# A change to a kernel

A Trainium2 kernel in Tile. Each change is traced through the code before it is run; then its result is given, and at the end why.

## The reference

~~~python
import numpy as np
import jax
import jax.numpy as jnp
def _softmax(x, axis=-1):
    return jax.nn.softmax(x, axis=axis)
def _gelu(x):
    return jax.nn.gelu(x, approximate=True)
def _silu(x):
    return jax.nn.silu(x)
def _sigmoid(x):
    return jax.nn.sigmoid(x)
def _layernorm(x, axis=-1, eps=1e-05):
    m = jnp.mean(x, axis=axis, keepdims=True)
    v = jnp.var(x, axis=axis, keepdims=True)
    return (x - m) / jnp.sqrt(v + eps)
def _scatter_add(tgt, idx, src, axis=0):
    return tgt.at[idx].add(src)
def _segment_sum(src, seg, n):
    return jax.ops.segment_sum(src, seg, n)
kernel_name = 'mk_adaln_d1_jaxref_r4_f4c4b8'
def setup_inputs(seed: int=0):
    np.random.seed(seed)
    _w = jnp.asarray
    def _L0_attn_setup():
        import jax, jax.numpy as jnp
        import numpy as np
        B, N, D_IN, D_OUT, H = (2, 512, 256, 256, 16)
        HEAD_DIM = D_OUT // H
        key = jax.random.key(seed)
        ks = jax.random.split(key, 8)
        s = 0.02
        return {'x': jax.random.normal(ks[0], (B, N, D_IN), dtype=jnp.float32), 'Wq': jax.random.normal(ks[1], (D_IN, D_OUT), dtype=jnp.float32) * s, 'Wk': jax.random.normal(ks[2], (D_IN, D_OUT), dtype=jnp.float32) * s, 'Wv': jax.random.normal(ks[3], (D_IN, D_OUT), dtype=jnp.float32) * s, 'Wo': jax.random.normal(ks[4], (D_OUT, D_OUT), dtype=jnp.float32) * s, 'bo': jnp.zeros((D_OUT,), dtype=jnp.float32), 'w': jax.random.uniform(ks[5], (H,), dtype=jnp.float32), 'v': jax.random.uniform(ks[6], (H,), dtype=jnp.float32)}
    _L0_attn_in = _L0_attn_setup()
    def _L0_ffn_setup():
        import jax, jax.numpy as jnp
        import numpy as np
        B, S, D = (4, 1024, 256)
        DD = 4 * D
        N_EXPERTS = 8
        CAPACITY = 1.0
        LN_EPS = 1e-05
        key = jax.random.key(seed)
        ks = jax.random.split(key, 8)
        s1 = 1.0 / np.sqrt(D)
        s2 = 1.0 / np.sqrt(DD)
        return {'x': jax.random.normal(ks[0], (B, S, D), jnp.float32), 'gate_w': jax.random.normal(ks[1], (N_EXPERTS, D), jnp.float32) * 0.02, 'ln_w': jnp.ones((D,), jnp.float32), 'ln_b': jnp.zeros((D,), jnp.float32), 'fc1s': jax.random.normal(ks[2], (N_EXPERTS, DD, D), jnp.float32) * s1, 'b1s': jax.random.normal(ks[3], (N_EXPERTS, DD), jnp.float32) * s1, 'fc2s': jax.random.normal(ks[4], (N_EXPERTS, D, DD), jnp.float32) * s2, 'b2s': jax.random.normal(ks[5], (N_EXPERTS, D), jnp.float32) * s2}
    _L0_ffn_in = _L0_ffn_setup()
    _L0_c = _w((lambda *s: np.random.randn(*s).astype(np.float32) * 0.05)(2, 256))
    _L0_wmod = _w((lambda *s: np.random.randn(*s).astype(np.float32) * 0.05)(256, 6 * 256) * 256 ** (-0.5))
    _d = {'L0_attn_x': _L0_attn_in['x'], 'L0_attn_Wq': _L0_attn_in['Wq'], 'L0_attn_Wk': _L0_attn_in['Wk'], 'L0_attn_Wv': _L0_attn_in['Wv'], 'L0_attn_Wo': _L0_attn_in['Wo'], 'L0_attn_bo': _L0_attn_in['bo'], 'L0_attn_w': _L0_attn_in['w'], 'L0_attn_v': _L0_attn_in['v'], 'L0_ffn_gate_w': _L0_ffn_in['gate_w'], 'L0_ffn_ln_w': _L0_ffn_in['ln_w'], 'L0_ffn_ln_b': _L0_ffn_in['ln_b'], 'L0_ffn_fc1s': _L0_ffn_in['fc1s'], 'L0_ffn_b1s': _L0_ffn_in['b1s'], 'L0_ffn_fc2s': _L0_ffn_in['fc2s'], 'L0_ffn_b2s': _L0_ffn_in['b2s'], 'L0_c': _L0_c, 'L0_wmod': _L0_wmod}
    _x0 = _d['L0_attn_x']
    _d['L0_attn_x'] = jax.random.normal(jax.random.fold_in(jax.random.key(seed), 1), (2, 2048, 256), dtype=_x0.dtype)
    del _x0
    return _d
def reference(L0_attn_x, L0_attn_Wq, L0_attn_Wk, L0_attn_Wv, L0_attn_Wo, L0_attn_bo, L0_attn_w, L0_attn_v, L0_ffn_gate_w, L0_ffn_ln_w, L0_ffn_ln_b, L0_ffn_fc1s, L0_ffn_b1s, L0_ffn_fc2s, L0_ffn_b2s, L0_c, L0_wmod):
    def _L0_attn_ref(x, Wq, Wk, Wv, Wo, bo, w, v):
        import jax, jax.numpy as jnp
        import numpy as np
        B, N, D_IN, D_OUT, H = (2, 512, 256, 256, 16)
        HEAD_DIM = D_OUT // H
        b, n, _ = x.shape
        h = w.shape[0]
        hd = Wq.shape[1] // h
        def proj(W):
            return (x @ W).reshape(b, n, h, hd).transpose(0, 2, 1, 3)
        q, k, val = (proj(Wq), proj(Wk), proj(Wv))
        pos = jnp.arange(n)
        R = jnp.abs(pos[:, None] - pos[None, :]).astype(x.dtype)
        wv = w[:, None, None]
        vv = v[:, None, None]
        R_hat = (1.0 + jnp.exp(vv)) / (1.0 + jnp.exp(vv - wv * R))
        scores = jax.nn.relu(jnp.einsum('bhqd,bhkd->bhqk', q, k)) * R_hat[None]
        causal = jnp.triu(jnp.ones((n, n), dtype=bool), k=1)
        scores = jnp.where(causal[None, None], -jnp.inf, scores)
        attn = jax.nn.softmax(scores / np.sqrt(hd).astype(x.dtype), axis=-1)
        ctx = jnp.einsum('bhqk,bhkd->bhqd', attn, val)
        ctx = ctx.transpose(0, 2, 1, 3).reshape(b, n, h * hd)
        return ctx @ Wo + bo
    def _L0_ffn_ref(x, gate_w, ln_w, ln_b, fc1s, b1s, fc2s, b2s):
        import jax, jax.numpy as jnp
        import numpy as np
        B, S, D = (4, 1024, 256)
        DD = 4 * D
        N_EXPERTS = 8
        CAPACITY = 1.0
        LN_EPS = 1e-05
        og_shape = x.shape
        d = og_shape[-1]
        xf = x.reshape(-1, d)
        bs = xf.shape[0]
        n = gate_w.shape[0]
        k = int(bs * CAPACITY) // n
        scores = jax.nn.softmax(xf @ gate_w.T, axis=-1)
        vals, idx = jax.lax.top_k(scores.T, k)
        kept_w = vals.T
        kept_idx = idx.T
        flat_idx = kept_idx.reshape(-1)
        y = xf[flat_idx].reshape(k, n, d)
        mu = y.mean(-1, keepdims=True)
        var = ((y - mu) ** 2).mean(-1, keepdims=True)
        y = (y - mu) * jax.lax.rsqrt(var + LN_EPS) * ln_w + ln_b
        h = jnp.einsum('knd,nfd->knf', y, fc1s) + b1s
        h = jax.nn.gelu(h, approximate=True)
        out = jnp.einsum('knf,ndf->knd', h, fc2s) + b2s
        out = out * kept_w[..., None]
        xf = xf.at[flat_idx].add(out.reshape(k * n, d))
        return xf.reshape(og_shape)
    x = L0_attn_x
    mod = (_silu(L0_c) @ L0_wmod).reshape(L0_c.shape[0], 6, 1, -1)
    sa, ca, ga, sb, cb, gb = (mod[:, 0], mod[:, 1], mod[:, 2], mod[:, 3], mod[:, 4], mod[:, 5])
    ga = (2 * (ga >= 0) - 1) * jnp.maximum(jnp.abs(ga), 0.25)
    gb = (2 * (gb >= 0) - 1) * jnp.maximum(jnp.abs(gb), 0.25)
    h = _layernorm(x, axis=-1) * (1 + ca) + sa
    x = x + ga * _L0_attn_ref(h, L0_attn_Wq, L0_attn_Wk, L0_attn_Wv, L0_attn_Wo, L0_attn_bo, L0_attn_w, L0_attn_v)
    h = _layernorm(x, axis=-1) * (1 + cb) + sb
    x = x + gb * _L0_ffn_ref(h, L0_ffn_gate_w, L0_ffn_ln_w, L0_ffn_ln_b, L0_ffn_fc1s, L0_ffn_b1s, L0_ffn_fc2s, L0_ffn_b2s)
    return x
_drawn_inputs = setup_inputs
def setup_inputs(seed=0):
    import zlib
    import numpy as np
    out = dict(_drawn_inputs(seed))
    spreads = {'L0_attn_bo': (0.0, 0.322), 'L0_ffn_ln_w': (1.0, 0.6), 'L0_ffn_ln_b': (0.0, 2.0)}
    factors = {'L0_attn_Wq': 8.0,
     'L0_attn_Wk': 8.0,
     'L0_attn_Wv': 8.0,
     'L0_attn_Wo': 8.0,
     'L0_attn_w': 8.0,
     'L0_attn_v': 8.0,
     'L0_ffn_b1s': 49.429,
     'L0_ffn_b2s': 64.0}
    for name, (base, spread) in spreads.items():
        noise = np.random.default_rng([zlib.crc32(name.encode()), seed]).standard_normal(out[name].shape)
        drawn = base * np.exp(spread * noise) if base else spread * noise
        out[name] = jnp.asarray(drawn.astype(out[name].dtype))
    for name, factor in factors.items():
        out[name] = (out[name] * factor).astype(out[name].dtype)
    return out
~~~

## The kernel

This version passes the check below. Parts that the changes do not touch are left out, as marked.

~~~python
from contextlib import ExitStack
import concourse.bass as bass
import concourse.tile as tile
from concourse import mybir
from concourse.bass import ds, ts
from concourse.masks import make_identity
from concourse._compat import with_exitstack
FP = mybir.dt.float32
BF = mybir.dt.bfloat16
HP = mybir.dt.float16
I32 = mybir.dt.int32
AF = mybir.ActivationFunctionType
ALU = mybir.AluOpType
AX = mybir.AxisListType
PSUM = bass.MemoryType.PSUM
DRAM = bass.MemoryType.DRAM
P = 128
B = 2
N = 2048
D = 256
H = 16
HD = D // H
RG = 4
HG = 2
VW = HD + 1
NQ = N // P
NT = B * NQ
NTOK = B * N
DC = D // P
E = 8
DF = 4 * D
FC = DF // P
CAP = NTOK // E
NS = CAP // P
EPS = 1e-5
TR = 64
TH = P // TR
RW = N + P
ZW = D + E
MASKED = -3.0e38
FAR = 1024.0
def bcast_rows(row: bass.AP, n: int) -> bass.AP:
    return row.rearrange("(o d) -> o d", o=1).broadcast_to([n, row.shape[0]])
def backwards(t: bass.AP, first: int, n: int) -> bass.AP:
    return bass.AP(tensor=t.tensor, offset=t.offset + first, ap=[list(t.ap[0]), [-1, n]])
def col(v: bass.AP) -> bass.AP:
    return v.rearrange("(h o) -> h o", o=1)
class Plan:
    SWITCH = 95
    WINDOW = 3413
    BUSY = 0.7
    def __init__(self):
        self.next = 0
        self.start()
    def start(self):
        self.pe = self.dve = self.act = self.pool = 0.0
        self.sc = self.av = 0.0
        self.free = [0.0, 0.0, 0.0]
        self.now = ""
        self.log = []
    def bank(self) -> int:
        self.next = min(range(3), key=lambda i: self.free[i])
        self.free[self.next] = max(self.pe, self.free[self.next]) + 1
        return self.next
    def two_banks(self) -> float:
        return sorted(self.free)[1]
    def mode(self, m: str):
        if m != self.now:
            self.pe += self.SWITCH
# ... lines 70 to 76 stand in the diff
        for n in ns:
            self.dve += P * n / 0.96 + 190
        self.sc = self.dve - 30
        for n in ns:
            self.dve += P * n / 1.92 + 185
        late = self.pool > self.dve
        self.pool = max(self.pool, self.dve) + 350 * len(ns)
        self.unmasked = self.dve + sum(P * n / 0.64 + 375 for n in after) - 700
        return self.pool if late else self.dve + 150
# ... lines 86 to 99 stand in the diff
        return self.av
    def small(self, pe: float, act: float, dve: float) -> float:
        if pe:
            self.mode("f")
            self.pe = max(self.pe, self.free[self.next] - 1)
            self.run(pe)
        if act:
            self.act = max(self.act, self.pe + 130) + act
            if pe:
                self.free[self.next] = self.act + 100
        if dve:
            self.dve = max(self.dve, self.pe + 130) + dve if pe and not act else self.dve + dve
            if pe and not act:
                self.free[self.next] = self.dve + 100
        return (self.dve if dve else self.act if act else self.pe) + 150
    def pooled(self, ns: float, start: float = 0.0) -> float:
        self.pool = max(self.pool, start, self.dve if not start else 0.0) + ns
        return self.pool + 150
    def bank_free(self) -> float:
        return min(self.free)
    def run(self, ns: float):
        self.log.append((self.pe, self.pe + ns))
        self.pe += ns
        while self.log and self.log[0][1] < self.pe - 2 * self.WINDOW:
            self.log.pop(0)
    def cold(self, gap: float) -> int:
        end = self.pe + gap
        busy = sum(max(0.0, b - max(a, end - self.WINDOW)) for a, b in self.log)
        if self.bank_free() > self.pe + 50:
            return 0
        return int(min(self.BUSY * self.WINDOW - busy, gap - 150) / 109)
    def warmed(self, n: int):
        self.free[self.next] = self.pe + 1
        self.run(109 * n)
@with_exitstack
def adaln_block_kernel(
    ctx: ExitStack,
    tc: tile.TileContext,
    x: bass.AP,
    wq: bass.AP,
    wk: bass.AP,
    wv: bass.AP,
    wo: bass.AP,
    bo: bass.AP,
    rw: bass.AP,
    rv: bass.AP,
    gate_wT: bass.AP,
    ln_w: bass.AP,
    ln_b: bass.AP,
    fc1T: bass.AP,
    b1T: bass.AP,
    fc2T: bass.AP,
    b2: bass.AP,
    cT: bass.AP,
    wmod: bass.AP,
    out: bass.AP,
):
    nc = tc.nc
    xr = x.rearrange("b n d -> (b n) d")
    outr = out.rearrange("b n d -> (b n) d")
    cst = ctx.enter_context(tc.tile_pool(name="cst", bufs=1))
    dram = ctx.enter_context(tc.tile_pool(name="dram", bufs=1, space=DRAM))
    rhat_d = dram.tile([H, RW], FP, name="rhat_d")
    z_d = dram.tile([NTOK, ZW], FP, name="z_d")
    q_d = [[dram.tile([P, 512], FP, name=f"q_d_{b}_{i}") for i in range(HG * 4)] for b in range(B)]
    k_d = [[dram.tile([P, 512], FP, name=f"k_d_{b}_{i}") for i in range(HG * 4)] for b in range(B)]
    v_d = [[dram.tile([512, 8 * VW], FP, name=f"v_d_{b}_{i}") for i in range(HG * 4)] for b in range(B)]
    ident = cst.tile([P, P], FP, name="ident")
    make_identity(nc, ident)
    ones_f = cst.tile([P, P], FP, name="ones_f")
    nc.vector.memset(ones_f, 1.0)
    mhalf = cst.tile([P, 1], FP, name="mhalf")
    nc.vector.memset(mhalf, -0.5)
    gw_sb = cst.tile([P, DC, E], FP, name="gw_sb")
    lnw_sb = cst.tile([P, DC], FP, name="lnw_sb")
    lnb_sb = cst.tile([P, DC], FP, name="lnb_sb")
    modr = cst.tile([P, B, 4, D], FP, name="modr")
    modc = cst.tile([P, 2, DC, B], FP, name="modc")
    gabo = cst.tile([P, B, D], FP, name="gabo")
    logits = cst.tile([P, NT, E], FP, name="logits")
# ... lines 180 to 191 left out
    PTB = 5
# ... lines 193 to 197 left out
    ps_sc = actx.enter_context(tc.tile_pool(name="ps_sc", bufs=1, space=PSUM))
    ps_tr = actx.enter_context(tc.tile_pool(name="ps_tr", bufs=1, space=PSUM))
    ps_av = actx.enter_context(tc.tile_pool(name="ps_av", bufs=1, space=PSUM))
    plan = Plan()
# ... lines 202 to 227 left out
    def first_loads():
# ... lines 229 to 232 left out
        for i, v in ((0, rv), (1, rw)):
            nc.sync.dma_start(
                out=vw[:, i : i + 1],
                in_=bass.AP(tensor=v.tensor, offset=v.offset, ap=[[1, H], [0, P // H], [1, 1]]),
# ... lines 237 to 260 left out
    RC = N * H // P
# ... lines 262 to 269 left out
    def by_distance():
# ... lines 271 to 275 left out
        nc.vector.tensor_scalar(row, row, P // H - 1, None, ALU.bitwise_and)
        first = aw.tile([P, 1], FP, name="first")
        nc.vector.tensor_copy(first, row)
        nc.vector.tensor_scalar(first, first, float(RC), None, ALU.mult)
# ... lines 280 to 283 left out
    def distances(rd, ev):
        nc.vector.tensor_scalar(rd, rd, 1.0, None, ALU.add)
        nc.vector.reciprocal(rd, rd)
        nc.vector.tensor_scalar(rd, rd, ev, 1.0 / float(HD) ** 0.5, ALU.mult, ALU.mult)
        none = ep.tile([H, P - 1], FP, name="none", tag="row", bufs=2)
# ... lines 289 to 291 left out
        nc.sync.dma_start(
            out=bass.AP(
                tensor=r.tensor, offset=r.offset + P - 1, ap=[[RW, H], [RC, P // H], [1, RC]]
# ... lines 295 to 307 left out
    def late_loads():
# ... lines 309 to 312 left out
        for h in range(H):
# ... lines 314 to 319 left out
    def gates(b: int):
# ... lines 321 to 327 left out
        def part(i: int):
# ... lines 329 to 356 left out
        work += [("pe", 427, lambda i=i: part(i), lambda: s["there"]) for i in range(8)]
# ... lines 358 to 360 left out
    def prologue(b: int, c: int, hT, first: bool):
# ... lines 362 to 380 left out
        def spread():
# ... lines 382 to 384 left out
            s["hT"] = hT if hT is not None else hTp.tile([P, DC, 512], FP, name=f"hT_{u}", tag="hT")
# ... lines 386 to 443 left out
        def chained(kind: str, cost: float, fn):
# ... lines 445 to 448 left out
        work = [chained("dma", 0, load)]
# ... lines 450 to 502 left out
    def epilogue(b: int, g: int):
# ... lines 504 to 587 left out
        def move(k: int):
            h2 = s["h2"][:, k, :]
            return sum_or_product(h2, h2, sb, ALU.add)
        def gated(k: int):
            h2 = s["h2"][:, k, :]
            return sum_or_product(h2, h2, gb, ALU.mult, False)
        def base(k: int):
            x1 = s["x1"][:, k, :]
            there = sum_or_product(x1, s["h2"][:, k, :], x1, ALU.add, False)
            nc.sync.dma_start(out=outr[ds(b * N + (4 * g + k) * P, P), :], in_=x1)
            return there
        def score(k: int):
            tr = turned([P, DC, P], f"trg_{u}_{k}")
            for f in range(DC):
                nc.tensor.transpose(tr[:, f, :], s["h2"][:, k, ts(f, P)], ident)
            s["hT2", k] = turned_out(f"hT2_{u}_{k}")
            nc.scalar.copy(s["hT2", k], tr)
            return plan.small(218, 380, 0)
        def gate(k: int):
            pg = turned([P, E], f"pg_{u}_{k}")
            for f in range(DC):
                nc.tensor.matmul(
                    pg, lhsT=s["hT2", k][:, f, :], rhs=gw_sb[:, f, :],
                    start=(f == 0), stop=(f == DC - 1),
                )
            nc.scalar.copy(logits[:, b * NQ + 4 * g + k, :], pg)
            return plan.small(200, 250, 0)
        def rows(k: int):
            z = ep.tile([P, D], FP, name=f"z_{u}_{k}", tag="row", bufs=2)
            nc.scalar.activation(
                z, s["h2"][:, k, :], AF.Identity, bias=s["nb3"][:, k : k + 1],
                scale=s["rs3"][:, k : k + 1],
            )
            nc.sync.dma_start(out=z_d[ds(b * N + (4 * g + k) * P, P), 0:D], in_=z)
            return plan.small(0, 600, 0)
        work = []
        early = []
        def piece(kind: str, cost: float, fn, name: str, k: int, *behind):
            work.append((
                kind, cost, (lambda: fn(k)), (first, name, k),
                [(first, *x) if isinstance(x, tuple) else (first, x, k) for x in behind],
            ))
        K = range(4)
        piece("dma", 0, lambda k: load(), "load", 0)
        work[0][4].append("prologues")
        if b:
            work[0][4].extend((first - 4, "base", k) for k in K)
        for k in K:
            piece("pool", 800, bias, "bias", k, ("load", 0))
        early, work = work, []
        piece("dma", 0, lambda k: begin(), "begin", 0)
        if b:
            work[0][4].extend((first - 4, x, k) for x in ("base", "gate") for k in K)
        for k in K:
            piece("pe", 218, turn, "turn", k, ("project", k - 2) if k > 1 else ("begin", 0))
            if g == 3 and k < 2:
                work[-1][4].append((first - 2, "gate", k + 2))
            piece("pe", 853, project, "project", k, "turn", "bias")
        for k in K:
            piece("pool", 800, add_to, "add", k, "project")
            piece("dve", 600, lambda k: stats(2, k), "stats", k, "add")
        piece("dve", 200, lambda k: power(2), "power", 0, *[("stats", k) for k in K])
        piece("dve", 1000, lambda k: spread(2), "spread", 0, "power")
        for k in K:
            piece("act", 520, norm, "norm", k, ("spread", 0))
            piece("pool", 800, widen, "widen", k, "norm")
            piece("pool", 800, move, "move", k, "widen")
        for k in K:
            piece(
                "pe", 218, score, "score", k, "move",
                ("gate", k - 2) if k > 1 else ("project", k + 2),
            )
            piece("pe", 200, gate, "gate", k, "score")
            piece("dve", 600, lambda k: stats(3, k), "stats3", k, "move")
        piece("dve", 200, lambda k: power(3), "power3", 0, *[("stats3", k) for k in K])
        piece("dve", 1000, lambda k: spread(3), "spread3", 0, "power3")
        for k in K:
            piece("act", 600, rows, "rows", k, ("spread3", 0), "score")
            piece("pool", 800, gated, "gated", k, "rows")
            piece("pool", 800, base, "base", k, "gated")
# ... lines 668 to 673 stand in the diff
        for qs in PACKS if qs[0] // 4 in gs
    ]
    asked = list(dict.fromkeys((b, h, qs[0] // 4) for b, h, qs in units))
    inputs = {}
    qrs = {}
    ctxs = {}
    groups = {}
    sums = {}
    queues = [[] for _ in range(RG)]
    order = []
    live = []
    turns = []
    closing = []
    dividing = []
    undivided = []
    there = {}
    read = [0] * B
    fillers = []
    held = [0]
    due = [0, 1, 0.0]
    serial = iter(range(1 << 20))
    FIRST_OUT = 11
    SOON = ("load", "bias", "begin", "turn", "project", "add")
    OPEN = 4
    groups_out = [[epilogue(b, g) for g in range(4)] for b in range(B)]
    made = {}
    begun = [0]
    def over():
        return begun[0] == len(units)
    avb = ps_av.tile([P, RG, P], FP, name="avb")
    def scores(i: int):
        b, h, qs = units[i]
        kr, tb, _ = inputs[b, h]
        qr = qrs[b, h, qs[0] // 4]
        sc = ps_sc.tile([P, RG, 512], FP, name=f"sc_{i}", tag="sc")
        s = sp.tile([P, N], FP, name=f"s_{i}", tag="s")
        m = stat.tile([P, 4], FP, name=f"m_{i}", tag="m", bufs=SB)
        at, spans = 0, []
        for q in qs:
            w = P * (q + 1) // RG
            for r in range(RG):
                nc.tensor.matmul(
                    sc[:, r, ds(at, w)],
                    lhsT=qr[ds(32 * r, HD), ts(q % 4, P)],
                    rhs=kr[ds(32 * r, HD), ts(r, w)],
                    start=True, stop=True,
                )
            spans.append((q, at, w))
            at += w
        for j, (q, at, w) in enumerate(spans):
            n = RG * w
            rev = bass.AP(
                tensor=tb.tensor, offset=tb.offset + n - 1, ap=[list(tb.ap[0]), [-w, RG], [-1, w]]
            )
            nc.vector.tensor_tensor_reduce(
                out=s[:, ds(RG * at, n)].rearrange("p (r w) -> p r w", w=w),
                in0=sc[:, :, ds(at, w)], in1=rev, scale=1.0, scalar=0.0,
                op0=ALU.mult, op1=ALU.max, accum_out=m[:, j : j + 1],
            )
        for j, (q, at, w) in enumerate(spans):
            n = RG * w
            nc.vector.tensor_scalar(
                s[:, ds(RG * at, n)], s[:, ds(RG * at, n)], 0.0, m[:, j : j + 1],
                ALU.max, ALU.subtract,
            )
            diag = s[:, ds(RG * at + n - P, P)]
            nc.gpsimd.affine_select(
                out=diag, in_=diag, pattern=[[-1, P]],
                compare_op=ALU.is_ge, fill=MASKED, base=0, channel_multiplier=1,
            )
        blocks = [(q, kt) for q in qs for kt in range(q + 1)]
        after_it = units[i + 1][2] if i + 1 < len(units) else []
        ready = plan.scored([q + 1 for q in qs], [q + 1 for q in after_it])
        turns.append(dict(i=i, s=s, blocks=blocks, at=0, ready=ready))
        live_of = turns[-1]
        live_of["left"] = len(blocks)
    def turn(kn: int):
        u = turns[0]
        b, h, qs = units[u["i"]]
        k0 = u["at"]
        kn = min(kn, len(u["blocks"]) - k0)
# ... lines 755 to 757 left out
        banks = plan.turned(kn)
# ... lines 759 to 762 left out
        for k in range(kn):
# ... lines 764 to 767 left out
        for a in range(TH):
            nc.scalar.activation(
                u["pt"][:, ds(k0, kn), ts(a, TR)], trs[a][:, :kn, :], AF.Exp
            )
        for k in range(k0, k0 + kn):
            q, kt = u["blocks"][k]
            g = q // 4
            if (b, h, g) not in groups:
                grp = dict(left=sum(4 * g + j + 1 for j in range(4)), id=(b, h, g))
# ... lines 777 to 781 left out
        u["at"] += kn
        if u["at"] == len(u["blocks"]):
            turns.pop(0)
    def heads_of(t: float):
# ... lines 786 to 788 left out
    def products(n: int, part: bool):
        plan.mode("av")
        for _ in range(n):
            ok = heads_of(plan.pe)
            if not ok or (len(ok) < RG and not part):
                break
            full = False
            for j in ok:
                grp, q, kt, u, k, _ = queues[j].pop(0)
                b, h, g = grp["id"]
                nc.tensor.matmul(
                    avb[ds(32 * j, 32), grp["slot"], :],
                    lhsT=inputs[b, h][2][:, ds((4 * kt + h % 4) * VW, 32)], rhs=u["pt"][:, k, :],
                    start=(kt == 0), stop=(kt == q),
                )
                u["left"] -= 1
                if u["left"] == 0:
                    live.remove(u)
                grp["left"] -= 1
                if grp["left"] == 0:
                    order.remove(grp)
                    full = True
                    grp["sb"] = avp.tile([P, P], FP, name=f"avs_{b}_{h}_{g}", tag="avs", bufs=3)
                    closing.append(grp)
            plan.product()
            if full:
                nc.scalar.copy(closing[-1]["sb"], avb[:, closing[-1]["slot"], :])
                closing[-1]["ready"] = plan.gathered()
                break
    def close_group():
        grp = closing.pop(0)
        b, h, g = grp["id"]
        if (b, h) not in sums:
            while len(undivided) == CSB or len(undivided) == CSB - 1 and not may_divide():
# ... lines 823 to 834 left out
        if h == H - 1 or (b, h) in PAIR:
# ... lines 836 to 838 left out
    def may_divide():
        return bool(dividing) and (not held[0] if dividing[0][0] == 0 else read[0] == NQ)
    def divide():
# ... lines 842 to 866 left out
        if h == H - 1:
            add(groups_out[b][gs[0]][1], False)
            i = turns[-1]["i"] if turns else 0
            more(max(i, H * len(PACKS)), FIRST_OUT * len(PACKS) if b < B - 1 else 12)
    def add(work: list, in_order: bool):
        fillers.append(dict(work=work, past=0.0, in_order=in_order))
    def open_pieces(kinds):
        ranks = [[], [], []]
        for w in fillers[:OPEN]:
            if w["in_order"]:
                kind, cost = w["work"][0][:2]
                if kind in kinds:
                    ranks[0].append((w, 0, kind, cost, after(w)))
                continue
            for at, (kind, cost, _, name, behind) in enumerate(w["work"]):
                if kind in kinds and all(x in made for x in behind):
                    p = w, at, kind, cost, max([0.0] + [made[x] for x in behind])
                    rank = 2 if name[1] in ("gated", "base", "rows") else int(
                        name[0] < 4 and name[1] not in SOON
                    )
                    ranks[rank].append(p)
        return sum(ranks, [])
    def after(w: dict) -> float:
        return w["work"][0][3]() if len(w["work"][0]) > 3 else w["past"]
    def make(w: dict, at: int):
        p = w["work"].pop(at)
        w["past"] = p[2]() or 0.0
        if not w["in_order"]:
            made[p[3]] = w["past"]
        if not w["work"]:
            fillers.remove(w)
    KINDS = ("pe", "dve", "act", "pool", "dma")
    def engine(kind: str) -> float:
        return dict(pe=plan.pe, dve=plan.dve, act=plan.act, pool=plan.pool).get(kind, plan.pe)
    def filler():
        best = min(open_pieces(KINDS), key=lambda x: max(x[4], engine(x[2])))
        if best[2] == "pe":
            plan.pe = max(plan.pe, best[4])
        make(best[0], best[1])
    def fill(kinds, gap: float, idle: float = 0.0):
        for w, at, kind, cost, t in open_pieces(kinds):
            if over() and engine(kind) > plan.pe + 300:
                continue
            if kind == "pe":
                wait = max(0.0, t - plan.pe, plan.bank_free() - plan.pe)
                if wait > idle or wait + cost + (0 if plan.now == "f" else 95) > gap:
                    continue
                plan.pe += wait
            elif kind == "pool":
                if not over() and (t > plan.pool or plan.pool + cost > plan.unmasked):
                    continue
            elif kind == "act" and plan.act > plan.pe + 250:
                continue
            elif t > max(plan.pe, engine(kind)):
                continue
            make(w, at)
            return True
        return False
    def warm(gap: float):
        n = plan.cold(gap)
        if n > 0:
            tr = turned([P, 4, P], f"warm_{next(serial)}")
            plan.mode("f")
            for k in range(n):
                nc.tensor.transpose(tr[:, k % 4, :], ident, ident)
            plan.warmed(n)
    def attention():
        i = 0
        while i < len(units) or turns or any(queues) or closing or dividing or fillers:
            t = plan.pe
            s_at = None
            to_come = i < len(PACKS) and units[i][2][-1] // 4 not in there
            if i < len(units) and not to_come and (not turns or turns[0]["i"] > i - SB):
                s_at = plan.sc
                if i < len(PACKS):
                    s_at = max(s_at, there[units[i][2][-1] // 4])
            t_at = None
            if turns and (turns[0]["at"] or len(live) < PTB):
                t_at = max(turns[0]["ready"], plan.two_banks())
            part = over() and not turns or len(live) >= PTB
            av_at = None
            heads = [q[0] for q in queues if q and q[0][0] in order[:2]]
            if len(heads) == RG or (part and heads):
                av_at = max([plan.av] + [x[5] for x in heads]) if len(heads) == RG else max(
                    plan.av, min(x[5] for x in heads)
                )
            c_at = closing[0]["ready"] if closing else None
            ats = [a for a in (s_at, t_at, av_at, c_at) if a is not None]
            if not ats:
                if may_divide():
                    divide()
                elif fillers:
# ... lines 959 to 964 stand in the diff
                    continue
                if i > len(PACKS):
                    warm(gap)
                plan.pe = t = max(plan.pe, min(ats))
                room = s_at - t if s_at is not None else 1e9
            if s_at is not None and s_at <= t + 60:
                scores(i)
                b, h, qs = units[i]
                for w in behind.pop(i, []):
                    w()
                if qs[0] % 4 == 0 and i >= 3:
# ... lines 976 to 981 stand in the diff
                begun[0] = i
# ... lines 983 to 989 stand in the diff
                continue
            if over() and may_divide():
                divide()
                continue
            if late(i) and (s_at is not None or to_come or over()) and fill(("pe",), room - 50):
                continue
            if c_at is not None and c_at <= t and plan.now in ("t", "f"):
                close_group()
            elif t_at is not None and t_at <= t and (
# ... lines 999 to 1017 stand in the diff
    behind = {}
    with tc.manual_schedule(engines={ENG.PE, ENG.DVE, ENG.Activation, ENG.Pool}):
        hT0 = cxp.tile([P, 4, DC, 512], FP, name="hT0", tag="ctx")
        ahead = [prologue(0, c, hT0[:, c, :, :], True) for c in range(4)]
        work = []
        def chunk(c: int):
            for _, _, w, *_ in ahead[c][11:16]:
                w()
            ahead[c + 2][0][2]()
            arrived(c)
        def arrived(c: int):
            keys(0, 0, c)
            values(0, 0, c)
            queries(c)
            there[c] = plan.act + 5000
            if c == 3:
                head_inputs(0, 1)
                after_chunks()
        def normed(c: int):
            for _, _, w, *_ in ahead[c][1:11]:
                w()
            return plan.dve
        def later(w):
            held[0] -= 1
            return w()
        def after_chunks():
            late_loads()
            for b in range(B):
                work.extend(gates(b))
            rest = []
            for c in range(4):
                new = prologue(1, c, None, False)
                for w in new[:11]:
                    work.append(w)
                    work.extend(rest[:2])
                    del rest[:2]
                work.extend(rest)
                rest = new[11:]
            work.extend(rest)
# ... lines 1057 to 1063 stand in the diff
        ahead[1][0][2]()
        counts()
        table = by_distance()
        for _, _, w, *_ in ahead[0][1:6]:
            w()
        distances(*table)
        for _, _, w, *_ in ahead[0][6:11]:
            w()
        modulation()
        narrow()
        head_inputs(0, 0, [])
        plan.start()
        for c in range(4):
            held[0] += len(ahead[c][16 if c < 2 else 25 :])
            work.extend(
                (k, n, lambda w=w: later(w), r) for k, n, w, r in ahead[c][16 if c < 2 else 25 :]
            )
        chunk(0)
        normed(1)
        chunk(1)
        normed(2)
        add(
            ahead[2][11:13] + [("dma", 0, lambda: normed(3))] + ahead[2][13:25]
            + [("dma", 0, lambda: arrived(2))] + ahead[3][11:25] + [("dma", 0, lambda: arrived(3))],
            True,
        )
        attention()
    actx.close()
    rt = ctx.enter_context(tc.tile_pool(name="rt", bufs=1))
    small = ctx.enter_context(tc.tile_pool(name="small", bufs=2))
    wp = ctx.enter_context(tc.tile_pool(name="wp", bufs=2))
    fp = ctx.enter_context(tc.tile_pool(name="fp", bufs=2))
    ps_r = ctx.enter_context(tc.tile_pool(name="ps_r", bufs=2, space=PSUM))
    ps_t = ctx.enter_context(tc.tile_pool(name="ps_t", bufs=2, space=PSUM))
    ps_h = ctx.enter_context(tc.tile_pool(name="ps_h", bufs=2, space=PSUM))
    ps_o = ctx.enter_context(tc.tile_pool(name="ps_o", bufs=2, space=PSUM))
    def weights(e: int):
        w1 = wp.tile([P, DC, DF], FP, name=f"w1_{e}", tag="w1")
        nc.sync.dma_start(out=w1, in_=fc1T[e].rearrange("(c p) f -> p c f", p=P))
        w2 = wp.tile([P, FC, D], FP, name=f"w2_{e}", tag="w2")
        nc.sync.dma_start(out=w2, in_=fc2T[e].rearrange("(c p) d -> p c d", p=P))
        b2b = wp.tile([P, D], FP, name=f"b2b_{e}", tag="b2b")
        nc.sync.dma_start(out=b2b, in_=bcast_rows(b2[e], P))
        return w1, w2, b2b
    WARM = 36
    b1_sb = rt.tile([P, E * FC], FP, name="b1_sb")
    nc.sync.dma_start(out=b1_sb, in_=b1T)
    red = rt.tile([P, NT], FP, name="red")
    nc.vector.tensor_reduce(red, logits, AX.X, ALU.max)
    score = rt.tile([P, NT, E], FP, name="score")
    nc.vector.tensor_tensor(
        score, logits, red.rearrange("p (t o) -> p t o", o=1).broadcast_to([P, NT, E]), ALU.subtract
    )
    nc.scalar.activation(score, score, AF.Exp)
    nc.vector.tensor_reduce(red, score, AX.X, ALU.add)
    nc.vector.reciprocal(red, red)
    nc.vector.tensor_tensor(
        score, score, red.rearrange("p (t o) -> p t o", o=1).broadcast_to([P, NT, E]), ALU.mult
    )
    nc.sync.dma_start(
        out=z_d[:, D:ZW].rearrange("(t p) e -> p t e", p=P), in_=score
    )
    HT = NT // 2
    rows = rt.tile([P, 2, P], FP, name="rows")
    tr = ps_t.tile([P, 2, P], FP, name="tr_rows", tag="t")
    for i in range(2):
        nc.tensor.transpose(
            tr[:, i, :], score[:, ts(i, HT), :].rearrange("p t e -> p (t e)"), ident
        )
    nc.vector.tensor_copy(rows, tr)
    rows_f = rows.rearrange("p h j -> p (h j)")
    mk = rt.tile([P, P], I32, name="mk")
    nc.gpsimd.iota(mk, pattern=[[1, P]], base=P, channel_multiplier=-1)
    nc.vector.tensor_scalar(mk, mk, E - 1, None, ALU.bitwise_and)
    same = rt.tile([P, P], FP, name="same")
    nc.gpsimd.tensor_copy(same, mk)
    nc.gpsimd.tensor_scalar(same, same, 0.0, None, ALU.is_equal)
    before = rt.tile([P, P], FP, name="before")
    nc.gpsimd.affine_select(
        out=before, in_=same, pattern=[[1, P]], compare_op=ALU.is_gt, fill=0.0, base=0,
# ... lines 1144 to 1154 left out
    for bit in range(TOP, -1, -2):
# ... lines 1156 to 1169 left out
        held = small.tile([P, 3], FP, name=f"held_{bit}", tag="held")
        many = small.tile([P, 1], FP, name=f"many_{bit}", tag="many")
        nc.vector.tensor_scalar(
            held, pcnt, float(CAP), None, ALU.is_ge, ALU.add, accum_out=many
        )
        inc = small.tile([P, 1], I32, name=f"inc_{bit}", tag="inc")
        nc.vector.tensor_scalar(inc, many, float(1 << bit), None, ALU.mult)
# ... lines 1177 to 1190 left out
    part = rt.tile([P, NS], FP, name="part")
    nc.gpsimd.iota(
        part, pattern=[[1, NS]], base=0, channel_multiplier=0,
# ... lines 1194 to 1207 left out
    run = rt.tile([P, 4, P], FP, name="run")
    nc.vector.tensor_tensor_scan(
        run.rearrange("p s j -> p (s j)"), seg.rearrange("p s j -> p (s j)"),
# ... lines 1211 to 1213 left out
    nc.vector.tensor_copy(tot.rearrange("p (s o) -> p s o", o=1), run[:, :, P - 1 : P])
# ... lines 1215 to 1217 left out
    nc.vector.tensor_tensor(
        run.rearrange("p s j -> p (s j)"), run.rearrange("p s j -> p (s j)"),
# ... lines 1220 to 1235 left out
    for i in range(2):
        nc.vector.scalar_tensor_tensor(
            slot[:, i, :], run[:, i, :], low[:, i : i + 1], hit[:, 0, i, :], ALU.add, ALU.mult
        )
        nc.vector.tensor_scalar(
            take[:, i, :], run[:, 2 + i, :], off[:, 0, 2 + i : 3 + i], float(CAP),
# ... lines 1242 to 1244 left out
        nc.vector.scalar_tensor_tensor(
            take[:, i, :], run[:, 2 + i, :], low[:, 2 + i : 3 + i], take[:, i, :],
# ... lines 1247 to 1264 left out
    def factors(e: int, s: dict):
        at = fp.tile([P, NT, NS], BF, name=f"at_{e}", tag="at")
        nc.vector.tensor_tensor(
            at, tile_of[:, :, e : e + 1].broadcast_to([P, NT, NS]),
            part.rearrange("p (o s) -> p o s", o=1).broadcast_to([P, NT, NS]), ALU.is_equal,
# ... lines 1270 to 1291 left out
    def gathered(e: int, s: dict):
# ... lines 1293 to 1295 left out
        nc.vector.scalar_tensor_tensor(
            s["idx"], pair[:, :, 0], float(P), pair[:, :, 1], ALU.mult, ALU.add
        )
        s["second"] = small.tile([P, NS], FP, name=f"second_{e}", tag="second")
        nc.vector.tensor_scalar(s["second"], pair[:, :, 0], float(NQ), None, ALU.is_ge)
# ... lines 1301 to 1362 left out
    with tc.manual_schedule(engines={ENG.PE, ENG.DVE, ENG.Activation, ENG.Pool}):
# ... lines 1364 to 1376 left out
        for e in range(E):
            s = state[e]
            nxt = state[e + 1] if e + 1 < E else None
            if nxt is not None:
# ... lines 1381 to 1383 left out
            for f in range(FC):
                hidden(e, s, f)
                if nxt is not None and f < PARTS:
                    one_hot(e + 1, nxt, f)
                if f >= PARTS:
                    if nxt is not None:
                        listed(e + 1, nxt, f - PARTS)
                    gate_of(e, s, f - PARTS)
            if nxt is not None:
                gathered(e + 1, nxt)
            for i in range(NS):
                if nxt is not None and i == NS - 1:
                    read_in(e + 1, nxt)
                put_out(e, s, i)
def _by_group(w, np):
    wide = np.zeros((D, H, 32), w.dtype)
    wide[:, :, :HD] = w.reshape(D, H, HD)
    return wide.reshape(D, H * 32)
# ... lines 1402 to 1438 left out
~~~

## The check

Each version is built for the chip and then run in the instruction-level simulator with its race detector on. The run must end, and the outputs must be finite and agree with the reference within bounds. A version can fail by a data race, a semaphore race, a deadlock, NaN or inf, wrong values, a read of memory that it has not written, or a refusal by the build. The simulator fills memory that was never written with NaN and refuses most reads of bytes that still belong to an earlier tile. Tile gives a tile its slot at its first write; tiles of one tag take their slots in the order in which the code first writes them, while other ready work may be reordered; a deadlock over slots is found when the kernel is built.

## Change 1, to the kernel above

~~~diff
--- before.py
+++ after.py
@@ -70,7 +70,7 @@
             self.now = m
     def scored(self, ns: list, after: list) -> float:
         self.mode("s")
-        self.pe = max(self.pe, self.sc)
+        self.pe = max(self.pe, self.sc) + 90
         for n in ns:
             self.run(max(0.417 * P * n, 4 * 54) + 30)
         self.dve = max(self.dve, self.pe + 130)
@@ -86,14 +86,14 @@
     def turned(self, kn: int) -> list:
         self.mode("t")
         banks = sorted(range(3), key=lambda i: self.free[i])[:TH]
-        self.run(54 * kn + 50)
+        self.run(66 * kn + 20)
         for a in banks:
             self.act = max(self.act + 10, self.pe + 130) + 61 * kn + 10
             self.free[a] = self.act + 150
         return banks
     def product(self):
         self.pe = max(self.pe, self.av)
-        self.run(218)
+        self.run(232)
     def gathered(self) -> float:
         self.act = max(self.act, self.pe + 150) + 250
         self.av = self.act + 100
@@ -668,6 +668,7 @@
         return early, work
     PACKS = [[0, 1, 2, 3], [4, 5], [6, 7]] + [[q] for q in range(8, NQ)]
     units = [(b, h, qs) for b in range(B) for h in range(H) for qs in PACKS]
+    PAIR_AT = len(units) - 2 * len(PACKS)
     PAIR = [(B - 1, H - 2), (B - 1, H - 1)]
     units = [u for u in units if u[:2] not in PAIR] + [
         (*PAIR[k], qs) for k, gs in ((0, (0, 1)), (1, (0, 1)), (0, (2,)), (1, (2,)), (0, (3,)), (1, (3,)))
@@ -959,6 +960,9 @@
                     filler()
                 continue
             room = s_at - t if s_at is not None else 1e9
+            held_up = s_at is None and i < len(units) and not to_come and t_at is not None
+            if held_up and t < t_at <= t + 330 and av_at is not None and not fill(("pe",), t_at - t):
+                plan.pe = t = t_at
             if min(ats) > t:
                 gap = min(ats) - t
                 if fill(("pe",), room if late(i) else gap + 120, gap):
@@ -976,6 +980,8 @@
                     queries(asked.index((b, h, qs[0] // 4)) + 2)
                 if qs == ([0, 1, 2, 3] if (b, h) == PAIR[0] else [4, 5]):
                     nh = b * H + h + 1
+                    while nh == H // 2 and held[0] or nh == H and any(w["in_order"] for w in fillers):
+                        make(next(w for w in fillers if w["in_order"]), 0)
                     if 1 < nh < B * H:
                         head_inputs(*divmod(nh, H))
                 i += 1
@@ -983,7 +989,10 @@
                 if may_divide():
                     divide()
                 n = 0
-                while n < (2 if i < len(units) - 16 else 4) and fill(("dve", "act", "pool", "dma"), 0):
+                paced = i < PAIR_AT
+                while n < (2 if paced else 4) and fill(
+                    KINDS[1:] if not paced or ahead_by(i) < 0 else KINDS[3:], 0
+                ):
                     n += 1
                 continue
             if fill(KINDS[1:] if over() else KINDS[2:], 0):
@@ -999,19 +1008,23 @@
                 plan.act - t < 700 or av_at is None or av_at > t
             ):
                 kn = 8
-                if room < 8 * 54 + 100:
-                    kn = max(4, int((room - 100) / 54))
+                if room < 8 * 66 + 115:
+                    kn = max(4, int((room - 115) / 66))
                 turn(kn)
             elif av_at is not None and av_at <= t:
-                products(max(1, min(4, int((room - 95) / 218))), part)
+                if held_up:
+                    room = t_at - t
+                products(max(1, min(4, int((room - 95) / 232))), part)
             elif c_at is not None and c_at <= t:
                 close_group()
             else:
                 raise AssertionError("nothing to do")
     def late(i: int):
+        return ahead_by(i) < (1.5 if plan.now == "f" else -1.5)
+    def ahead_by(i: int) -> float:
         i0, i1, n = due
         left = sum(len(w["work"]) for w in fillers)
-        return left > n * max(0.0, i1 - i) / (i1 - i0) + (-1.5 if plan.now == "f" else 1.5)
+        return n * max(0.0, i1 - i) / (i1 - i0) - left
     def more(i: int, units_for: int):
         due[:] = i, i + units_for, sum(len(w["work"]) for w in fillers)
     ENG = mybir.EngineType
@@ -1057,7 +1070,7 @@
             work.append(("dma", 0, lambda: made.update(prologues=0.0)))
             add(work, True)
             add(sum((x[0] for x in groups_out[0]), []), False)
-            more(6, H * len(PACKS) - 21)
+            more(begun[0], H * len(PACKS) - 24 - begun[0])
         behind[28 * len(PACKS)] = [lambda: add(sum((x[0] for x in groups_out[1]), []), False)]
         ahead[0][0][2]()
         first_loads()
~~~

### Trace

1. The hunks, in order.
 - `scored`, `turned`, `product`: constants of the time model only (+90, `66 * kn + 20`, 232). No buffer.
 - `PAIR_AT = len(units) - 2 * len(PACKS)`: a Python integer taken before the last two heads are reordered.
 - `attention`, first hunk: `held_up`, a conditional `fill(("pe",), ...)`, and `plan.pe = t = t_at`. It moves issue order.
 - `attention`, second hunk: a `while` that calls `make` on in-order fillers before `head_inputs` for head 8 and head 16.
 - `attention`, third hunk: the fill after `scores` is restricted to `KINDS[3:]` when work is ahead.
 - `attention`, fourth hunk: `kn` constants, and `room = t_at - t` before `products`.
 - `late` is rewritten through `ahead_by`; `more(begun[0], ...)` sets a new pace.
 No tile, tag, shape, access pattern or engine operand is added. Apart from the bank choices and the block counts per turn, the main effects are on the order in which existing pieces are emitted for PE, DVE, Activation and Pool, whose order is kept by `tc.manual_schedule`.

2. Model constants. `scored` returns times used as `ready`, and `plan.sc` is used as `s_at`. Adding 90 keeps `plan.pe` finite and increasing. `turned` still returns `TH` = 2 banks out of three. `banks` and `plan.next` still choose among 0, 1, 2, so no PSUM bank is renamed. The bank choice may shift, but Tile derives waits from the tiles actually accessed, so the bank choice carries no correctness by itself.

3. `kn` bounds. The branch is taken for `room < 8 * 66 + 115 = 643`. At room 642 the value is int(527/66) = 7; at 500 it is 5; at 100 it is 0, and `max(4, ...)` gives 4. The range 4 to 7 plus the default 8 equals the old range, and `turn` clips with `min(kn, len(u["blocks"]) - k0)`. The slice `trs[a][:, :kn, :]` never exceeds 8.

4. `held_up` when `fill` returns False. Does jumping to `t_at` reach `raise AssertionError("nothing to do")`? After the jump `t = t_at`, so `t_at <= t`. The turn branch fails only if `av_at` is set and `av_at <= t`, and then the `products` branch catches it. `s_at` is None by the definition of `held_up`. The assertion is unreachable. `t_at` requires `turns[0]["at"] or len(live) < PTB`, so the live limit of 5 is still respected.

5. `held_up` when `fill` returns True. There is no `continue`, so `t`, `av_at`, `t_at` and `c_at` are stale. Is any of them then a promise on missing state? `fill` runs one PE filler piece, from the epilogue, prologue or `gates` lists. The PE pieces named in the printed lines (`part`, `turn`, `project`, `score`, `gate`) do not touch `turns`, `queues` or `closing`; some of their bodies and some prologue bodies are left out. `turns[0]`, the queue heads and `closing[0]` remain valid. If `min(ats) > t`, the next block either continues after another fill or sets `t = max(plan.pe, min(ats))`, after which at least one candidate is due. With only `c_at` due, `close_group` runs. With `av_at` due, `products` computes `heads_of(plan.pe)` at a time no earlier than `t`, so heads that were ready remain so. Stale values cost time, not correctness.

6. `products` under `held_up`. `room = t_at - t` may be below 95 or negative; `max(1, min(4, ...))` gives 1. For `t_at - t` = 330 it is int(235/232) = 1. At least one product is attempted, so the loop advances. With `held_up` true `t_at` is not None, so the subtraction is defined. The matmul flags `start=(kt == 0), stop=(kt == q)` follow queue pops, which remain FIFO per queue.

7. The forced `while`. `nh == H // 2 and held[0] or nh == H and any(...)`: precedence groups each `and` first. There are 3 + 8 = 11 packs. Head 7 with `[4, 5]` is unit 7*11+1 = 78, so `nh` = 8 there; head 15 is unit 166, so `nh` = 16. Middle trip, head 3: both tests are false and nothing is made. Could `next(...)` raise StopIteration with `held[0]` positive? The held pieces go into `work` before `chunk(0)`, and `after_chunks` adds `work` as an in-order filler when chunk 3 arrives. `to_come` blocks each of the first packs until `there` has its chunk, so by unit 78 every chunk is there and this has happened. `held[0]` drops by one in each `later`, and those pieces stand first in `work`. It reaches 0 while pieces are still left, and the test ends. At unit 166 the loop empties `work`; its last piece runs `made.update(prologues=0.0)` and `make` removes the empty list, so `any` turns false.

8. Can forcing create a slot cycle? In-order pieces are made in the same list order, merely with fewer foreign pieces between them. Their predecessors all precede them in that list or are emitted before it is added, and `make` does not depend on model time. Live `pt` and `s` tiles were written by earlier instructions and are not reallocated here. Batch 0's epilogue `load` waits for `"prologues"`, so it cannot hold slots in the midst. Some bodies of `prologue` are left out, so their tags cannot be enumerated. The forced flush also places the prologue(1) writes of `q_d`, `k_d` and `v_d` ahead of `head_inputs(1, 0)`, which makes a read of unwritten DRAM less possible.

9. Pacing. Could withholding DVE pieces stall for ever? `ahead_by` is `n * max(0, i1 - i) / (i1 - i0) - left`. At i = 152, i1 is reached (begun + 152 - begun); the first term is 0 and any remaining work makes it negative, so `KINDS[1:]` returns. First trips: `begun[0]` is at most a few units, since `to_come` holds for `i < 11`, so i1 - i0 is about 145 and there is no division by zero. From unit 330 `paced` is false. After the last score `not ats` leads to `filler()`, which takes any kind. `open_pieces` examines four lists in order, and the printed epilogue dependencies point to its own list or earlier ones, so an openable piece exists.

10. `late`. Old: `left > X + (-1.5 if f else 1.5)`. New: `X - left < 1.5 if f else -1.5`, which rearranges to the same inequality. It is an identity.

11. `avs` has three slots. Could delayed closing produce a fourth copy before `close_group`'s reads are emitted? `products` stops at one full group, and a following turn sets mode "t", after which a due `c_at` is closed first. The smallest group needs 10 products, at most 4 of them from one queue, and at most 4 per queue come per call. Accumulating three unclosed groups would need a long run without turns, which `PTB` = 5 live tiles bound, and `c_at` is a candidate in `ats`. No printed line brings that about.

12. Weighing. The riskiest change is the forced flush at units 78 and 166, closed by the in-order `make` and by `work` holding all held pieces. Next is the fall-through after `fill`, closed by the unchanged queues. Left-out piece bodies keep some slot risk. The forecast is that the version passes.

Verdict before the run: it passes the check (chance of passing: 89 in 100).

### Result

The version passed the check.

## Why change 1 passed

A near version produced NaN or inf:

~~~text
NonfiniteError: v_d_1_3_105 has 34816 nan elements, 100%
~~~

From that version to this one:

~~~diff
--- before.py
+++ after.py
@@ -981,4 +981,6 @@
                 if qs == ([0, 1, 2, 3] if (b, h) == PAIR[0] else [4, 5]):
                     nh = b * H + h + 1
+                    while nh == H // 2 and held[0] or nh == H and any(w["in_order"] for w in fillers):
+                        make(next(w for w in fillers if w["in_order"]), 0)
                     if 1 < nh < B * H:
                         head_inputs(*divmod(nh, H))
@@ -1069,5 +1071,5 @@
             add(work, True)
             add(sum((x[0] for x in groups_out[0]), []), False)
-            more(begun[0], H * len(PACKS) - 16 - begun[0])
+            more(begun[0], H * len(PACKS) - 24 - begun[0])
         behind[28 * len(PACKS)] = [lambda: add(sum((x[0] for x in groups_out[1]), []), False)]
         ahead[0][0][2]()
~~~

The easiest place to break is `head_inputs(*divmod(nh, H))` at `nh == H`, head 0 of batch 1. Its input tiles `k_d` and `v_d` of batch 1 are filled by `prologue(1, c, None, False)` pieces, which sit in an in-order filler and are emitted only when pacing gets to them. The model time guarantees nothing. A read emitted before the write has no earlier write to wait for.

The line that keeps it right is `while nh == H // 2 and held[0] or nh == H and any(w["in_order"] for w in fillers):` with `make(next(...), 0)`. At unit 15*11 + 1 = 166 it emits every remaining in-order piece before the read.

The near version lacks that loop, and its pace ended at 176 - 16 = 160 instead of 152. It stopped with `v_d_1_3_105 has 34816 nan elements, 100%`. A `v_d` tile has 512 * 8 * 17 = 69632 elements, so 34816 is half of one, 512 * 68. The name carries b = 1. Index 3 is likely the last chunk of the first head group; the message does not name the reader, and the bodies of `head_inputs` and `prologue` are left out. The earlier pace end alone is only a preference; the loop alone is the guarantee. The rule comes from code order and the message.

On a chip. No chip run of this version is shown, and a pass in the simulator leaves that open.

The trace in hindsight. Step 7 decided it: it ran both tests of the loop at units 78 and 166 and showed that `work` is emptied. Step 8 then tied that to the `v_d` writes standing ahead of `head_inputs(1, 0)`, but only as "less possible", and step 12 ranked the flush as a risk and not as the guard; the near run shows that without it and with the later pace end the read meets unwritten DRAM. Steps 5 and 8 rest partly on left-out prologue bodies; the pass settles the slot doubt of step 8 and the `avs` doubt of step 11 for this build. The loop without the new pace end, and the reverse, are not run.

To carry over. When a change re-paces work that a scheduler emits by a time model, check each read of a DRAM tile for a line that forces its writing pieces to be emitted first, since pacing alone does not.
